# A change to a kernel

A Trainium2 kernel in raw Bass. Each change is traced through the code before it is run; then its result is given, and at the end why.

## The inputs

The reference program's inputs, by name, type and shape:

~~~text
x: float32 [12500, 128]
src: int32 [412500]
dst: int32 [412500]
edge_attr_32: float32 [412500, 32]
edge_weight: float32 [412500]
L0_gnn_w_in: float32 [128, 64]
L0_gnn_b_in: float32 [64]
L0_gnn_w_f1: float32 [32, 64]
L0_gnn_b_f1: float32 [64]
L0_gnn_w_f2: float32 [64, 64]
L0_gnn_b_f2: float32 [64]
L0_gnn_w_o1: float32 [64, 128]
L0_gnn_b_o1: float32 [128]
L0_gnn_w_o2: float32 [128, 128]
L0_gnn_b_o2: float32 [128]
L1_gnn_W: float32 [128, 128]
L1_gnn_b: float32 [128]
L1_gnn_gamma: float32 [128]
L1_gnn_beta: float32 [128]
~~~

## The kernel

This version passes the check below. Parts that the changes do not touch are left out, as marked.

~~~python
from contextlib import ExitStack
import concourse.bass as bass
from concourse import mybir
F32 = mybir.dt.float32
BF16 = mybir.dt.bfloat16
I32 = mybir.dt.int32
U32 = mybir.dt.uint32
ALU = mybir.AluOpType
ACT = mybir.ActivationFunctionType
AX = mybir.AxisListType
P = 128
N, E = 12500, 412500
D, F, R = 128, 64, 32
J = 8
GE = J * P
G = -(-E // GE)
SEEN = G * GE - E
GC = -(-G // P)
GPAD = 416
PAD_NODE = N
TRASH = N + 1
NT = 99 * P
K = 4
NP, NC = 125, 100
B = 4
NB = NC // B
BW = B * NP
LN_EPS = BN_EPS = 1e-5
ZERO_COLS = 1056
ZEROED = 48
WORK = 11808
def ready(g, depth):
    return g + 1 + depth
def free(g):
    return g + 1
def over(eng, n, body):
    with eng.Fori(0, n // 2) as i:
        body(2 * i, 0, i)
        body(2 * i + 1, 1, i)
    if n % 2:
        body(n - 1, 0, n // 2)
def pipelined(eng, n, first, step, last):
    first(0, 0, 0)
    with eng.Fori(0, n // 2) as i:
        step(2 * i, 0, i)
        step(2 * i + 1, 1, i)
    last(n - 1, 0, n // 2)
INPUTS = {"x": "x", "src": "src", "dst": "dst", "edge_attr": "edge_attr_32", "edge_weight": "edge_weight",
# ... lines 49 to 52 left out
class Memory:
    def __init__(self, nc, ctx):
        def sb(name, shape, dt=F32):
            return ctx.enter_context(nc.sbuf_tensor(name, shape, dt))
        self.h_tab = nc.dram_tensor("h_tab", [NT, F], F32)
        self.h_parts = nc.dram_tensor("h_parts", [NT, 3 * F], BF16)
        self.y_tab = nc.dram_tensor("y_tab", [NT, D], F32)
        self.agg_tab = [nc.dram_tensor(f"agg_tab{k}", [NT, F], F32) for k in range(K)]
        self.out_tab = [nc.dram_tensor(f"out_tab{k}", [NT, D], F32) for k in range(K)]
        self.src_hl = nc.dram_tensor("src_hl", [GC * P, 2, GE], BF16)
        self.dst_hl = nc.dram_tensor("dst_hl", [GC * P, 2, GE], BF16)
        self.deg_tab = nc.dram_tensor("deg_tab", [2, NT], F32)
        self.dinv_tab = nc.dram_tensor("dinv_tab", [N], F32)
# ... lines 66 to 79 left out
        self.winid = sb("winid", [P, GC * P])
        self.flag_i = sb("flag_i", [1, 1], I32)
        self.zeros = sb("zeros", [P, ZERO_COLS])
        self.w_in_s = sb("w_in_s", [D, F])
# ... lines 84 to 97 left out
        self.ps = ctx.enter_context(nc.psum_tensor("ps", [P, 8, 512], F32))
        self.xs_flat = self.xs.rearrange("p c d -> p (c d)")
        self.agg_added = [ctx.enter_context(nc.semaphore(f"agg_added{k}")) for k in range(K)]
        self.out_added = [ctx.enter_context(nc.semaphore(f"out_added{k}")) for k in range(K)]
def zero_table(eng, table, width, zeros, done):
    flat = table.rearrange("(p r) d -> p (r d)", p=P)
    per = NT * width // P // 3
    for t in range(3):
        n = per // ZERO_COLS
        eng.dma_start(flat[:, t * per:(t + 1) * per].rearrange("p (n c) -> p n c", n=n),
                      zeros[:, :].unsqueeze(1).to_broadcast([P, n, ZERO_COLS])).then_inc(done, 16)
def setup(nc, m, io):
# ... lines 110 to 127 left out
    spans = work[0:1, 5700:5700 + P]
    flag_f = work[0:1, 5900:5901]
    psT = [ps[:, 0, 0:BW], ps[:, 1, 0:BW]]
    psH = [ps[0:NP, 2, 0:B * F], ps[0:NP, 3, 0:B * F]]
# ... lines 132 to 134 left out
    with ExitStack() as ctx:
        def sem(name):
            return ctx.enter_context(nc.semaphore(name))
# ... lines 138 to 142 left out
        s_lim, s_limT, s_bc = sem("limits"), sem("limits_turned"), sem("bases_out")
        s_sp, s_fl, s_trash = sem("span_row"), sem("flag_steps"), sem("trash_set")
        s_xT, s_xTc, s_h, s_hb = sem("x_turned"), sem("xT_copied"), sem("h_made"), sem("h_biased")
        s_hst, s_hpad = [sem("h_stored0"), sem("h_stored1")], sem("h_pad_stored")
# ... lines 147 to 153 left out
        NW = 13
# ... lines 155 to 173 left out
            def store(q, s, turn):
                sp.wait_ge(s_split, 4 * q + 4)
                sp.dma_start(h_rows[:, bass.ds(q * (B * F), B * F)], hb[s]).then_inc(s_hst[s], 16)
                sp.dma_start(hp_rows[:, bass.ds(q * (B * 3 * F), B * 3 * F)],
                             hp[s].rearrange("p t n f -> p (t n f)")).then_inc(s_hst[s], 16)
            def load_x(q, s):
                sp.dma_start(xb[s], x_rows[:, bass.ds(q * (B * D), B * D)]).then_inc(s_xb[s], 16)
            def store_and_load(q, s, turn):
                store(q, s, turn)
                load_x(q + 2, s)
# ... lines 184 to 217 left out
            def copy(q, s, turn):
                act.wait_ge(s_xT, ready(q, 0))
                act.wait_ge(s_h, free(q))
                nc.scalar.copy(xT[s], psT[s]).then_inc(s_xTc, 1)
# ... lines 222 to 226 left out
        def _(pool):
# ... lines 228 to 241 left out
            for k in range(K):
                pool.wait_ge(m.agg_added[k], ZEROED)
        @block.tensor
        def _(pe):
# ... lines 246 to 272 left out
                for t in range(B):
                    tr = pe.transpose(psT[s][:, NP * t:NP * t + NP], xb[s][:, D * t:D * t + D],
                                      m.ident[0:NP, 0:NP])
                tr.then_inc(s_xT, 1)
                pe.wait_ge(s_xTc, ready(q, 2))
                pe.wait_ge(s_hb, free(q))
                for t in range(B):
                    mm = pe.matmul(psH[s][:, F * t:F * t + F], xT[s][:, NP * t:NP * t + NP], m.w_in_s[:, :],
                                   start=True, stop=True)
                mm.then_inc(s_h, 1)
            over(pe, NB, turn)
        @block.vector
        def _(dve):
            nc.vector.memset(m.w1_s[:, :, :], 0.0)
            nc.vector.memset(m.w2_s[:, :], 0.0)
            nc.vector.memset(m.zeros[:, :], 0.0).then_inc(s_const, 1)
            nc.vector.memset(ig["src"][:, (GC - 1) * GE:GC * GE], PAD_NODE).then_inc(s_pad, 1)
            nc.vector.memset(ig["dst"][:, (GC - 1) * GE:GC * GE], PAD_NODE).then_inc(s_pad, 1)
            nc.vector.memset(m.half[:, :], 0.5)
            nc.vector.memset(m.ones3[:, :], 1.0)
            nc.vector.memset(m.ones[:, :], 1.0).then_inc(s_const, 1)
            nc.vector.memset(m.split[:, :], 1.0).then_inc(s_const, 1)
            dve.wait_ge(s_const, 3)
            nc.vector.memset(m.split[0:1, :], float(P)).then_inc(s_const, 1)
            for a, name in enumerate(("src", "dst")):
                dve.wait_ge(s_idx[name], 48)
                nc.vector.tensor_copy(fg[name], ig[name]).then_inc(s_fg, 1)
            dve.wait_ge(s_fg, 2)
            v = fg["dst"].rearrange("p (c e) -> p c e", c=GC)
            nc.vector.tensor_reduce(lim[:, 0:GC], v, AX.X, ALU.min).then_inc(s_lim, 1)
            nc.vector.tensor_reduce(lim[:, GC:2 * GC], v, AX.X, ALU.max).then_inc(s_lim, 1)
            dve.wait_ge(s_lim, 2)
            nc.vector.tensor_tensor(lim[:, 2 * GC:3 * GC], lim[:, GC:2 * GC], lim[:, 0:GC],
                                    ALU.subtract).then_inc(s_lim, 1)
            dve.wait_ge(s_lim, 3)
            nc.vector.tensor_reduce(lim[:, 3 * GC:3 * GC + 1], lim[:, 2 * GC:3 * GC], AX.X, ALU.max).then_inc(s_lim, 1)
            n = 0
            for name in ("src", "dst"):
                o = cols[name].rearrange("p (g j) -> p j g", j=J)
                for c in range(GC):
                    ng = P if (c + 1) * P <= GPAD else GPAD - c * P
                    for jh in range(2):
                        dve.wait_ge(s_cols, n + 1)
                        nc.vector.tensor_copy(o[:, 4 * jh:4 * jh + 4, c * P:c * P + ng],
                                              psC[n % 2].rearrange("p (j g) -> p j g", j=4)[:, :, 0:ng]).then_inc(s_colsdone, 1)
                        n += 1
            dve.wait_ge(s_pool, 6)
            dve.wait_ge(s_colsdone, n)
            nc.vector.tensor_scalar(m.srcT[:, :], m.srcF[:, :], m.trash[:, 0:1], None, ALU.subtract).then_inc(s_srcT, 1)
            for n in range(2 * GC):
                name, c = ("src", "dst")[n // GC], n % GC
                piece = ig[name][:, c * GE:(c + 1) * GE]
                if n >= 1:
                    dve.wait_ge(s_hl, n)
                nc.vector.tensor_scalar(hi_i, piece, 7, None, ALU.logical_shift_right).then_inc(s_int, 1)
                nc.vector.tensor_scalar(lo_i, piece, P - 1, None, ALU.bitwise_and).then_inc(s_int, 1)
                dve.wait_ge(s_int, 2 * n + 2)
                if n >= 2:
                    dve.wait_ge(s_hlst[n % 2], 16 * (n // 2))
                nc.vector.tensor_copy(hl[n % 2][:, 0, :], hi_i)
                nc.vector.tensor_copy(hl[n % 2][:, 1, :], lo_i).then_inc(s_hl, 1)
            dve.wait_ge(s_limT, 2)
            nc.vector.tensor_copy(m.base_bc[:, :], psM).then_inc(s_bc, 1)
            nc.vector.tensor_copy(m.base_i[:, :], psM[0:1, :]).then_inc(s_bc, 1)
            nc.vector.tensor_scalar(work[:, 5950:5951], m.trash[:, 0:1], float(TRASH), None, ALU.subtract).then_inc(s_bc, 1)
            dve.wait_ge(s_bc, 3)
            nc.vector.tensor_scalar(m.winid[:, :], m.base_bc[:, :], work[:, 5950:5951], None, ALU.add).then_inc(s_bc, 1)
            nc.vector.tensor_reduce(flag_f, psS[0:1, 0:P], AX.X, ALU.max).then_inc(s_fl, 1)
            dve.wait_ge(s_fl, 1)
            nc.vector.tensor_scalar(m.flag_i[:, :], flag_f, float(P), None, ALU.is_lt).then_inc(s_fl, 1)
            dve.wait_ge(s_b2in, 16)
            nc.vector.tensor_copy(b2_high, b2_f).then_inc(s_b2, 1)
            dve.wait_ge(s_b2, 1)
            nc.vector.tensor_tensor(b2_rest, b2_f, b2_high, ALU.subtract).then_inc(s_b2, 1)
            nc.vector.tensor_scalar(b2_row, b2_high, m.ident[0:3, 0:1], None, ALU.mult).then_inc(s_b2, 1)
            dve.wait_ge(s_b2, 3)
            nc.vector.tensor_copy(b2_mid, b2_rest).then_inc(s_b2, 1)
            dve.wait_ge(s_b2, 4)
            nc.vector.tensor_tensor(b2_low, b2_rest, b2_mid, ALU.subtract).then_inc(s_b2, 1)
            nc.vector.scalar_tensor_tensor(b2_row, b2_mid, m.ident[0:3, 1:2], b2_row, ALU.mult, ALU.add).then_inc(s_b2, 1)
            dve.wait_ge(s_b2, 6)
            for j in range(J):
                nc.vector.scalar_tensor_tensor(m.b2_s[:, F * j:F * j + F], b2_low, m.ident[0:3, 2:3], b2_row,
                                               ALU.mult, ALU.add).then_inc(s_b2, 1)
            dve.sem_inc(s_hb, 2)
            dve.sem_inc(s_hst[0], 32)
            dve.sem_inc(s_hst[1], 32)
            dve.wait_ge(s_hl, 2 * GC)
            def bias(q, s, turn):
                dve.wait_ge(s_h, ready(q, 2))
                dve.wait_ge(s_hst[s], 32 * turn + 32)
                nc.vector.tensor_tensor(hb[s].rearrange("p (t f) -> p t f", t=B),
                                        psH[s].rearrange("p (t f) -> p t f", t=B),
                                        m.bin_s[0:NP, :].unsqueeze(1).to_broadcast([NP, B, F]), ALU.add).then_inc(s_hb, 1)
                dve.wait_ge(s_hb, ready(q, 2))
                h4, rest4 = (v.rearrange("p (t f) -> p t f", t=B) for v in (hb[s], h_rest))
                nc.vector.tensor_copy(hp[s][:, :, 0, :], h4).then_inc(s_split, 1)
                dve.wait_ge(s_split, 4 * q + 1)
                nc.vector.tensor_tensor(rest4, h4, hp[s][:, :, 0, :], ALU.subtract).then_inc(s_split, 1)
                dve.wait_ge(s_split, 4 * q + 2)
                nc.vector.tensor_copy(hp[s][:, :, 1, :], rest4).then_inc(s_split, 1)
                dve.wait_ge(s_split, 4 * q + 3)
                nc.vector.tensor_tensor(hp[s][:, :, 2, :], rest4, hp[s][:, :, 1, :], ALU.subtract).then_inc(s_split, 1)
            over(dve, NB, bias)
def filter_layer(nc, m, io):
    ps, work = m.ps, m.work
    def slots(at, width, n=2):
        return [work[:, at + width * s:at + width * s + width] for s in range(n)]
    attr = slots(0, J * R)
    weight = slots(512, J)
    srow = [v[0:2, :].bitcast(BF16) for v in slots(544, GE // 2)]
    drow = [v[0:2, :].bitcast(BF16) for v in slots(1568, GE // 2)]
    hwin = [v.bitcast(BF16) for v in slots(2640, 3 * F // 2)]
    attrT = work[:, 2832:3088]
    log1p = work[:, 3088:3600]
    relu = work[:, 3600:4112]
    hid = slots(4112, 512)
    pick = [v.bitcast(BF16) for v in slots(5136, J * P // 2)]
    same = [v.bitcast(BF16) for v in slots(7136, J * P // 2)]
    weighed = work[:, 8160:8672]
    msg = work[:, 8672:9184]
    parts = [v.bitcast(BF16) for v in slots(9184, 3 * J * F // 2)]
    summed = slots(10720, J * F)
    sidx = [v.bitcast(U32) for v in slots(11744, J)]
    earlier = slots(11760, J)
    first = work[:, 11776:11776 + J]
    count = slots(11784, 2)
    gidx = [v.bitcast(U32) for v in slots(11788, J)]
    grow = slots(5136, J * F)
    one_lo = work[:, 6160:6672].bitcast(BF16)
    one_hi = work[:, 6672:6672 + 396].bitcast(BF16)
    dst_i = work[:, 2592:2592 + J].bitcast(I32)
    lo_i = work[:, 2600:2600 + J].bitcast(I32)
    hi_i = work[:, 2608:2608 + J].bitcast(I32)
    lo_f = work[:, 2616:2616 + J]
    hi_f = work[:, 2624:2624 + J]
    NHI = NT // P
    deg_hl = work[0:NHI, 8160:8160 + P]
    degrow = m.arena[0:2, :]
# ... lines 412 to 419 left out
    with ExitStack() as ctx:
        def sem(name):
            return ctx.enter_context(nc.semaphore(name))
# ... lines 423 to 440 left out
        def load(sp, g, s, turn, windows, last=False):
            at = E - GE if last else g * GE
            sp.dma_start(attr[s], io["edge_attr"][bass.ds(at, GE), :].rearrange("(p j) r -> p (j r)", p=P)).then_inc(loaded[s], 16)
            sp.dma_start(weight[s], io["edge_weight"][bass.ds(at, GE)].rearrange("(p j) -> p j", p=P)).then_inc(loaded[s], 16)
            sp.dma_start(srow[s], m.src_hl[bass.ds(g, 1), :, :].rearrange("o t e -> (o t) e")).then_inc(loaded[s], 16)
            if windows:
                sp.dma_start(drow[s], m.dst_hl[bass.ds(g, 1), :, :].rearrange("o t e -> (o t) e")).then_inc(loaded[s], 16)
                base = sp.value_load(m.base_i[0:1, bass.ds(g, 1)], min_val=0, max_val=N)
                sp.dma_start(hwin[s], m.h_parts[bass.ds(base, P), :]).then_inc(loaded[s], 16)
        def loads(windows):
            return 16 * (5 if windows else 3)
        def sync_way(sp, windows):
            load(sp, 0, 0, 0, windows)
            load(sp, 1, 1, 0, windows)
            with sp.Fori(0, (G - 3) // 2) as i:
                for s in range(2):
                    sp.wait_ge(msg_done, 2 * i + s + 2)
                    load(sp, 2 * i + s + 2, s, i + 1, windows)
            sp.wait_ge(msg_done, G - 3 + 2)
            load(sp, G - 1, 0, 0, windows, last=True)
        @block.sync
        def _(sp):
            flag = sp.value_load(m.flag_i[0:1, 0:1], min_val=0, max_val=1)
            with sp.If(flag == 1):
                sync_way(sp, True)
# ... lines 466 to 487 left out
        def pick_half(pe, g, s, q):
            pe.wait_ge(pick_done, 2 * g + q + 1)
            pe.matmul(ps_dst, m.split[:, :], drow[s][:, 512 * q:512 * q + 512], start=True, stop=True).then_inc(dst_out, 1)
        def pe_front_b(pe, g, s, turn, windows):
            pe.wait_ge(attr_copied, ready(g, 1))
            for q in range(4):
                mm = pe.matmul(ps_hid[:, P * q:P * q + P], m.w1_s[:, q % 2, :], attrT[:, P * (q // 2):P * (q // 2) + P],
                               start=True, stop=True)
            mm.then_inc(hid_made, 1)
# ... lines 497 to 520 left out
        def pe_back_b(pe, g, s, turn, windows):
            pe.wait_ge(same_done, ready(g, 1))
            pe.wait_ge(low_done, ready(g, 1))
            pe.wait_ge(sum_copied, free(g))
            for j in range(J):
                for n in range(3):
                    at = J * F * n + F * j
                    mm = pe.matmul(ps_sum[:, F * j:F * j + F], same[s][:, P * j:P * j + P], parts[s][:, at:at + F],
                                   start=(n == 0), stop=(n == 2))
            mm.then_inc(sum_made, 1)
        def tensor_way(pe, windows):
            def first_(g, s, turn):
                pe_front_a(pe, g, s, turn, windows)
                pe_front_b(pe, g, s, turn, windows)
                if windows:
                    pick_half(pe, g, s, 1)
            def step(g, s, turn):
                n, ns, nturn = g + 1, 1 - s, turn + s
                pe_front_a(pe, n, ns, nturn, windows)
                pe_front_b(pe, n, ns, nturn, windows)
                pe_back_a(pe, g, s, turn, windows)
                if windows:
                    pick_half(pe, n, ns, 1)
                pe_back_b(pe, g, s, turn, windows)
            def last(g, s, turn):
                pe_back_a(pe, g, s, turn, windows)
                pe_back_b(pe, g, s, turn, windows)
            pipelined(pe, G, first_, step, last)
        @block.tensor
        def _(pe):
# ... lines 551 to 554 left out
            pe.sem_inc(deg_counted, 1)
            flag = pe.value_load(m.flag_i[0:1, 0:1], min_val=0, max_val=1)
            with pe.If(flag == 1):
                tensor_way(pe, True)
# ... lines 559 to 563 left out
        def act_front(act, g, s, turn):
            act.wait_ge(attr_turned, ready(g, 0))
            act.wait_ge(hid_made, free(g))
            nc.scalar.copy(attrT, ps_attr).then_inc(attr_copied, 1)
            act.wait_ge(hid_made, ready(g, 1))
            act.wait_ge(hid_done, free(g))
            nc.scalar.activation(log1p, ps_hid, ACT.Abs, bias=m.b1_s[:, 0:1]).then_inc(act_steps, 1)
            nc.scalar.activation(relu, ps_hid, ACT.Relu, bias=m.b1_s[:, 0:1])
            act.wait_ge(act_steps, 2 * g + 1)
            nc.scalar.activation(log1p, log1p, ACT.Exp, scale=-1.0).then_inc(act_steps, 1)
            act.wait_ge(act_steps, 2 * g + 2)
            nc.scalar.activation(log1p, log1p, ACT.Ln, scale=0.5, bias=m.half[:, 0:1]).then_inc(ln_made, 1)
        def act_back(act, g, s, turn):
            act.wait_ge(msg_done, ready(g, 1))
            act.wait_ge(sum_made, free(g))
            nc.scalar.copy(parts[s][:, 0:J * F], msg).then_inc(high_done, 1)
            act.wait_ge(rest_done, ready(g, 0))
            nc.scalar.copy(parts[s][:, J * F:2 * J * F], msg).then_inc(mid_done, 1)
            act.wait_ge(sum_made, ready(g, 2))
            for k in range(K):
                act.wait_ge(m.agg_added[k], 32 * g + ZEROED - 32)
            nc.scalar.copy(summed[s], ps_sum).then_inc(sum_copied, 1)
        @block.scalar
        def _(act):
            act.preload_act_table_set("natural_log_exp_and_others")
            act.sem_inc(attr_copied, 1)
            act.sem_inc(ln_made, 1)
            act.sem_inc(sum_copied, 1)
            def step(g, s, turn):
                act_front(act, g + 1, 1 - s, turn + s)
                act_back(act, g, s, turn)
            pipelined(act, G, lambda g, s, t: act_front(act, g, s, t), step, lambda g, s, t: act_back(act, g, s, t))
        def dve_pick(dve, g, s, q):
            if q == 0:
                dve.wait_ge(row_picked, free(g))
            dve.wait_ge(dst_out, 2 * g + q + 1)
            half = P // 2
            nc.vector.tensor_scalar(pick[s].rearrange("w (j e) -> w e j", j=J)[:, half * q:half * q + half, :],
                                    ps_dst.rearrange("w (e j) -> w e j", j=J), m.winid[:, bass.ds(g, 1)], 0.0,
                                    ALU.is_equal, ALU.add, accum_out=count[s][:, q:q + 1]).then_inc(pick_done, 1)
        def dve_onehots(dve, g, s):
            nc.vector.tensor_copy(dst_i, m.dstF[:, bass.ds(g * J, J)]).then_inc(digits, 1)
            dve.wait_ge(digits, 5 * g + 1)
            nc.vector.tensor_scalar(hi_i, dst_i, 7, None, ALU.logical_shift_right).then_inc(digits, 1)
            nc.vector.tensor_scalar(lo_i, dst_i, P - 1, None, ALU.bitwise_and).then_inc(digits, 1)
            dve.wait_ge(digits, 5 * g + 3)
            nc.vector.tensor_copy(hi_f, hi_i).then_inc(digits, 1)
# ... lines 611 to 618 left out
        def dve_front_a(dve, g, s, turn, windows):
            if windows:
                dve_pick(dve, g, s, 0)
            else:
                if not isinstance(g, int):
                    dve.wait_ge(msg_done, g)
                nc.vector.tensor_copy(gidx[s], m.dstF[:, bass.ds(g * J, J)]).then_inc(gidx_done, 1)
        def dve_same(dve, g, s, tiles):
            if 0 in tiles:
                dve.wait_ge(src_out, ready(g, 0))
                dve.wait_ge(sum_made, free(g))
            for j in tiles:
                mm = nc.vector.scalar_tensor_tensor(same[s][:, P * j:P * j + P], ps_src.rearrange("p (e j) -> p j e", j=J)[:, j, :],
                                                    m.srcF[:, bass.ds(g * J + j, 1)], m.below[:, :], ALU.is_equal, ALU.mult,
                                                    accum_out=earlier[s][:, j:j + 1])
            if J - 1 in tiles:
                mm.then_inc(same_done, 1)
        def dve_front_b(dve, g, s, turn, windows):
# ... lines 637 to 644 left out
            for k in range(K):
                dve.wait_ge(m.agg_added[k], 32 * g + ZEROED - 32)
            nc.vector.tensor_scalar(sidx[s], first, m.trash[:, 0:1], None, ALU.add).then_inc(idx_done, 1)
            dve.wait_ge(ln_made, ready(g, 1))
            dve.wait_ge(filt_made, free(g))
# ... lines 650 to 663 left out
        def dve_rest(dve, g, s):
            dve.wait_ge(high_done, ready(g, 0))
            nc.vector.tensor_tensor(msg, msg, parts[s][:, 0:J * F], ALU.subtract).then_inc(rest_done, 1)
        def dve_low(dve, g, s):
            dve.wait_ge(mid_done, ready(g, 0))
            nc.vector.tensor_tensor(parts[s][:, 2 * J * F:], msg, parts[s][:, J * F:2 * J * F], ALU.subtract).then_inc(low_done, 1)
        def dve_degrees(dve, g, windows):
            if windows:
                base = dve.value_load(m.base_i[0:1, bass.ds(g, 1)], min_val=0, max_val=N)
                dve.wait_ge(deg_turned, ready(g, 0))
                here = degrow[:, bass.ds(base, P)]
                nc.vector.tensor_tensor(here, here, ps_deg, ALU.add).then_inc(deg_added, 1)
                dve.wait_ge(deg_added, ready(g, 1))
        def vector_way(dve, windows):
            def first_(g, s, turn):
                dve_front_a(dve, g, s, turn, windows)
                dve_same(dve, g, s, range(J))
                dve_front_b(dve, g, s, turn, windows)
            def step(g, s, turn):
                n, ns, nturn = g + 1, 1 - s, turn + s
                dve_front_a(dve, n, ns, nturn, windows)
                dve_back(dve, g, s, turn, windows)
                dve_same(dve, n, ns, range(0, J // 2))
                dve_rest(dve, g, s)
                dve_same(dve, n, ns, range(J // 2, J))
                dve_degrees(dve, g, windows)
                dve_low(dve, g, s)
                dve_front_b(dve, n, ns, nturn, windows)
            def last(g, s, turn):
                dve_back(dve, g, s, turn, windows)
                dve_rest(dve, g, s)
                dve_degrees(dve, g, windows)
                dve_low(dve, g, s)
            pipelined(dve, G, first_, step, last)
        @block.vector
        def _(dve):
# ... lines 700 to 706 left out
            dve.wait_ge(deg_added, 1)
            flag = dve.value_load(m.flag_i[0:1, 0:1], min_val=0, max_val=1)
            with dve.If(flag == 1):
                vector_way(dve, True)
# ... lines 711 to 717 left out
        def gather(pool, g, s, turn):
            pool.wait_ge(gidx_done, ready(g, 0))
            if not isinstance(g, int):
                pool.wait_ge(msg_done, g)
            pool.sem_inc(pool_turn, 1)
            for j in range(J):
                nc.gpsimd.indirect_dma_start(
                    out=grow[s][:, F * j:F * j + F], out_offset=None, in_=m.h_tab[:, :],
                    in_offset=bass.IndirectOffsetOnAxis(ap=gidx[s][:, j:j + 1], axis=0)).then_inc(gathered[s], 16)
        def scatter(pool, g, s, turn):
            pool.wait_ge(idx_done, ready(g, 0))
            pool.wait_ge(sum_copied, ready(g, 1))
            for j in range(J):
                k = j % K
                pool.wait_ge(m.agg_added[k], 32 * g + 16 * (j // K) + ZEROED)
                pool.sem_inc(pool_turn, 1)
                nc.gpsimd.indirect_dma_start(
                    out=m.agg_tab[k][:, :], out_offset=bass.IndirectOffsetOnAxis(ap=sidx[s][:, j:j + 1], axis=0),
                    in_=summed[s][:, F * j:F * j + F], in_offset=None,
                    compute_op=ALU.add).then_inc(m.agg_added[k], 16)
        @block.gpsimd
        def _(pool):
            flag = pool.value_load(m.flag_i[0:1, 0:1], min_val=0, max_val=1)
            with pool.If(flag == 1):
                over(pool, G, lambda g, s, turn: scatter(pool, g, s, turn))
            with pool.Else():
                def step(g, s, turn):
                    gather(pool, g + 1, 1 - s, turn + s)
                    scatter(pool, g, s, turn)
                pipelined(pool, G, lambda g, s, t: gather(pool, g, s, t), step, lambda g, s, t: scatter(pool, g, s, t))
            for k in range(K):
                pool.wait_ge(m.agg_added[k], 32 * G + ZEROED)
def layer_norm_stats(nc, dve, m, work_at, steps, waited, base, q, s, mv):
    dve.sem_inc(waited, 1)
# ... lines 752 to 763 left out
def node_update(nc, m, io):
# ... lines 765 to 771 left out
    LN_AT = 5632
# ... lines 773 to 786 left out
    with ExitStack() as ctx:
        def sem(name):
            return ctx.enter_context(nc.semaphore(name))
# ... lines 790 to 805 left out
            def load(q, s, turn):
                sp.wait_ge(agg_sum, free(q))
                for k in range(K):
                    sp.dma_start(tabs[s][:, B * F * k:B * F * k + B * F],
                                 m.agg_tab[k][0:N, :].rearrange("(p c) d -> p (c d)", p=NP)[:, bass.ds(q * (B * F), B * F)]
                                 ).then_inc(tabs_in[s], 16)
# ... lines 812 to 814 left out
            def store(q, s, turn):
                sp.wait_ge(y_scaled, ready(q, 1))
                sp.dma_start(m.y_tab[0:N, :].rearrange("(p c) d -> p (c d)", p=NP)[:, bass.ds(q * (B * D), B * D)],
                             yb[s]).then_inc(y_stored[s], 16)
# ... lines 819 to 827 left out
            def turn_agg(q, s):
                pe.wait_ge(agg_sum, ready(q, 2))
                pe.wait_ge(agg_copied, free(q))
                for t in range(B):
                    tr = pe.matmul(ps_a[s][:, NP * t:NP * t + NP], agg[s][:, F * t:F * t + F], m.ident[0:NP, 0:NP],
                                   start=True, stop=True)
                tr.then_inc(agg_turned, 1)
            def hidden(q, s):
                pe.wait_ge(agg_copied, ready(q, 2))
                pe.wait_ge(ln_made, free(q))
                pe.matmul(ps_h[s], m.wo1_s[:, :], aggT[s], start=True, stop=True).then_inc(hid_made, 1)
            def output(q, s):
                pe.wait_ge(hid_done, ready(q, 1))
                pe.wait_ge(res_done, free(q))
                pe.matmul(ps_o[s], m.ones[:, 0:NP], m.bo2_s[:, :], start=True, stop=False, skip_group_check=True)
                for t in range(B):
                    mm = pe.matmul(ps_o[s][:, D * t:D * t + D], hid[s][:, NP * t:NP * t + NP], m.wo2_s[:, :],
                                   start=False, stop=(t == B - 1), skip_group_check=True)
                mm.then_inc(out_made, 1)
            def first(q, s, turn):
                turn_agg(q, s)
                hidden(q, s)
            def step(q, s, turn):
                turn_agg(q + 1, 1 - s)
                hidden(q + 1, 1 - s)
                output(q, s)
# ... lines 854 to 857 left out
            def turn_x(q, s):
                pe.wait_ge(x_done, ready(q, 0))
                pe.wait_ge(xT_copied, free(q))
                for t in range(B):
                    tr = pe.transpose(ps_xT[s][:, NP * t:NP * t + NP], xn[s][:, D * t:D * t + D],
                                      m.ident[0:NP, 0:NP])
                tr.then_inc(x_turned, 1)
            def times_w(q, s):
                pe.wait_ge(xT_copied, ready(q, 2))
                if not isinstance(q, int):
                    pe.wait_ge(y_scaled, q)
                for t in range(B):
                    mm = pe.matmul(ps_y[s][:, D * t:D * t + D], xT[s][:, NP * t:NP * t + NP], m.W_s[:, :],
                                   start=True, stop=True)
                mm.then_inc(y_made, 1)
            def turn_y(q, s):
                pe.wait_ge(y_scaled, ready(q, 1))
                pe.wait_ge(yT_copied, free(q))
                for t in range(B):
                    tr = pe.transpose(ps_yT[s][:, NP * t:NP * t + NP], yb[s][:, D * t:D * t + D], m.ident[0:NP, 0:NP])
                tr.then_inc(y_turned, 1)
            def first_y(q, s, turn):
                turn_x(q, s)
                times_w(q, s)
            def step_y(q, s, turn):
                turn_x(q + 1, 1 - s)
                times_w(q + 1, 1 - s)
                turn_y(q, s)
            pipelined(pe, NB, first_y, step_y, lambda q, s, turn: turn_y(q, s))
        @block.gpsimd
        def _(pool):
            pool.sem_inc(x_kept, 2)
            def keep(q, s, turn):
                pool.wait_ge(x_done, ready(q, 0))
                pool.sem_inc(x_seen, 1)
                nc.gpsimd.tensor_copy(m.xs_flat[:, bass.ds(q * (B * D), B * D)], xn[s]).then_inc(x_kept, 1)
            over(pool, NB, keep)
# ... lines 895 to 901 left out
            def step(q, s, turn):
                act.wait_ge(agg_turned, ready(q, 2))
                act.wait_ge(hid_made, free(q))
                nc.scalar.copy(aggT[s], ps_a[s]).then_inc(agg_copied, 1)
                act.wait_ge(hid_made, ready(q, 2))
                act.wait_ge(hid_done, free(q))
                nc.scalar.activation(log1p, ps_h[s], ACT.Abs, bias=m.bo1_s[:, 0:1]).then_inc(act_steps, 1)
                nc.scalar.activation(relu, ps_h[s], ACT.Relu, bias=m.bo1_s[:, 0:1])
                act.wait_ge(act_steps, 2 * q + 1)
                nc.scalar.activation(log1p, log1p, ACT.Exp, scale=-1.0).then_inc(act_steps, 1)
                act.wait_ge(act_steps, 2 * q + 2)
                nc.scalar.activation(log1p, log1p, ACT.Ln, scale=0.5, bias=m.half[:, 0:1]).then_inc(ln_made, 1)
# ... lines 914 to 921 left out
            def step_y(q, s, turn):
                act.wait_ge(x_turned, ready(q, 2))
                act.wait_ge(y_made, free(q))
                nc.scalar.copy(xT[s], ps_xT[s]).then_inc(xT_copied, 1)
                act.wait_ge(y_made, ready(q, 2))
                act.wait_ge(y_stored[s], 16 * turn + 16)
                act.wait_ge(y_turned, free(q))
                for t in range(B):
                    last = nc.scalar.activation(yb[s][:, D * t:D * t + D], ps_y[s][:, D * t:D * t + D], ACT.Copy,
                                                scale=m.dinv[:, bass.ds(q * B + t, 1)])
                last.then_inc(y_scaled, 1)
            over(act, NB, step_y)
        @block.vector
        def _(dve):
# ... lines 936 to 943 left out
            def sum_tables(q, s, turn):
                dve.wait_ge(tabs_in[s], 16 * K * (turn + 1))
                dve.wait_ge(agg_turned, free(q))
                nc.vector.tensor_reduce(agg[s], tabs[s].rearrange("p (k n) -> p n k", k=K), AX.X,
                                        ALU.add).then_inc(agg_sum, 1)
            def add_hidden(q, s, turn):
                dve.wait_ge(ln_made, ready(q, 2))
                dve.wait_ge(out_made, free(q))
                nc.vector.tensor_tensor(hid[s], relu, log1p, ALU.add).then_inc(hid_done, 1)
            def residual(q, s, turn):
                dve.wait_ge(out_made, ready(q, 2))
                here = m.xs_flat[:, bass.ds(q * (B * D), B * D)]
                nc.vector.tensor_tensor(here, here, ps_o[s], ALU.add).then_inc(res_done, 1)
                dve.wait_ge(res_done, ready(q, 2))
                layer_norm_stats(nc, dve, m, LN_AT, steps, waited, 3 * q, q, s, mv)
            def first(q, s, turn):
                sum_tables(q, s, turn)
                add_hidden(q, s, turn)
            def step(q, s, turn):
                sum_tables(q + 1, 1 - s, turn + s)
                add_hidden(q + 1, 1 - s, turn + s)
                residual(q, s, turn)
            pipelined(dve, NB, first, step, residual)
            dve.wait_ge(steps, 3 * NB)
            mvv = mv.rearrange("p (c s) -> p c s", s=2)
            nc.vector.tensor_scalar(var, mvv[:, :, 1], LN_EPS, None, ALU.add).then_inc(var_done, 1)
            dve.wait_ge(std_done, 1)
            nc.vector.reciprocal(rstd, rstd).then_inc(rstd_done, 1)
            dve.wait_ge(rstd_done, 1)
            dve.sem_inc(yT_copied, 2)
            def norm(q, s, turn):
                dve.wait_ge(x_kept, free(q))
                dve.wait_ge(x_turned, free(q))
                for t in range(B):
                    here = m.xs_flat[:, bass.ds(q * (B * D) + t * D, D)]
                    last = nc.vector.tensor_scalar(xn[s][:, D * t:D * t + D], here, mv[:, bass.ds(q * (2 * B) + 2 * t, 1)],
                                                   rstd[:, bass.ds(q * B + t, 1)], ALU.subtract, ALU.mult)
                last.then_inc(x_done, 1)
            def keep_yT(q, s, turn):
                dve.wait_ge(y_turned, ready(q, 2))
                nc.vector.tensor_copy(rows[:, bass.ds(q * B, B), :], ps_yT[s].rearrange("f (t p) -> f t p", t=B)).then_inc(yT_copied, 1)
            def step_y(q, s, turn):
                norm(q + 1, 1 - s, turn)
                keep_yT(q, s, turn)
            pipelined(dve, NB, norm, step_y, keep_yT)
def graph_layer(nc, m, io):
    ps, work = m.ps, m.work
    def slots(at, width):
        return [work[:, at + width * s:at + width * s + width] for s in range(2)]
# ... lines 993 to 1010 left out
    with ExitStack() as ctx:
        def sem(name):
            return ctx.enter_context(nc.semaphore(name))
# ... lines 1014 to 1022 left out
        def gather(pool, g, s, turn, used):
            pool.wait_ge(gidx_done, ready(g, 0))
            pool.wait_ge(used, free(g))
            pool.sem_inc(pool_turn, 1)
            for j in range(J):
                nc.gpsimd.indirect_dma_start(
                    out=grow[s][:, D * j:D * j + D], out_offset=None, in_=m.y_tab[:, :],
                    in_offset=bass.IndirectOffsetOnAxis(ap=gidx[s][:, j:j + 1], axis=0)).then_inc(gathered[s], 16)
        def scatter(pool, g, s, turn):
            pool.wait_ge(idx_done, ready(g, 0))
            pool.wait_ge(sum_copied, ready(g, 1))
            for j in range(J):
                k = j % K
                pool.wait_ge(m.out_added[k], 32 * g + 16 * (j // K) + ZEROED)
                pool.sem_inc(pool_turn, 1)
                nc.gpsimd.indirect_dma_start(
                    out=m.out_tab[k][:, :], out_offset=bass.IndirectOffsetOnAxis(ap=sidx[s][:, j:j + 1], axis=0),
                    in_=summed[s][:, D * j:D * j + D], in_offset=None,
                    compute_op=ALU.add).then_inc(m.out_added[k], 16)
        @block.gpsimd
        def _(pool):
            flag = pool.value_load(m.flag_i[0:1, 0:1], min_val=0, max_val=1)
            with pool.If(flag == 1):
                over(pool, G, lambda g, s, turn: gather(pool, g, s, turn, win_made))
            with pool.Else():
                for k in range(K):
                    zero_table(pool, m.out_tab[k], D, m.zeros, m.out_added[k])
                def step(g, s, turn):
                    gather(pool, g + 1, 1 - s, turn + s, sum_made)
                    scatter(pool, g, s, turn)
                pipelined(pool, G, lambda g, s, turn: gather(pool, g, s, turn, sum_made), step,
                          lambda g, s, turn: scatter(pool, g, s, turn))
                for k in range(K):
                    pool.wait_ge(m.out_added[k], 32 * G + ZEROED)
                pool.sem_inc(all_added, 1)
            pool.wait_ge(pool_turn, G)
        @block.tensor
        def _(pe):
            pe.sem_inc(win_made, 2)
            pe.sem_inc(sum_made, 2)
            flag = pe.value_load(m.flag_i[0:1, 0:1], min_val=0, max_val=1)
            with pe.If(flag == 1):
                def window(g, s, turn):
                    pe.wait_ge(gathered[s], 128 * turn + 128)
                    pe.wait_ge(pick_done, ready(g, 0))
                    pe.wait_ge(win_added, free(g))
                    for j in range(J):
                        mm = pe.matmul(ps_win[s], grow[s][:, D * j:D * j + D], pick[s][:, P * j:P * j + P],
                                       start=(j == 0), stop=(j == J - 1))
                    mm.then_inc(win_made, 1)
                over(pe, G, window)
            with pe.Else():
                def spread(g, s, turn):
                    pe.wait_ge(loaded[s], 16 * turn + 16)
                    pe.wait_ge(same_done, free(g))
                    for q in range(2):
                        mm = pe.matmul(ps_dst[:, 512 * q:512 * q + 512], m.split[:, :], drow[s][:, 512 * q:512 * q + 512],
                                       start=True, stop=True)
                    mm.then_inc(dst_out, 1)
                def sums(g, s, turn):
                    pe.wait_ge(same_done, ready(g, 1))
                    pe.wait_ge(gathered[s], 128 * turn + 128)
                    pe.wait_ge(sum_copied, free(g))
                    for j in range(J):
                        mm = pe.matmul(ps_sum[:, D * j:D * j + D], same[s][:, P * j:P * j + P], grow[s][:, D * j:D * j + D],
                                       start=True, stop=True)
                    mm.then_inc(sum_made, 1)
                def step(g, s, turn):
                    spread(g + 1, 1 - s, turn + s)
                    sums(g, s, turn)
                pipelined(pe, G, spread, step, sums)
                with pe.Fori(0, NB) as q:
                    pe.wait_ge(tot_done, q + 1)
                    for t in range(B):
                        tr = pe.transpose(ps_tot[:, NP * t:NP * t + NP], total[:, D * t:D * t + D], m.ident[0:NP, 0:NP])
                    tr.then_inc(tot_turned, 1)
            pe.wait_ge(gathered[0], 128)
        @block.sync
        def _(sp):
            flag = sp.value_load(m.flag_i[0:1, 0:1], min_val=0, max_val=1)
            with sp.If(flag == 0):
                def load(g, s, turn):
                    sp.wait_ge(same_done, g)
                    sp.dma_start(drow[s], m.dst_hl[bass.ds(g, 1), :, :].rearrange("o t e -> (o t) e")).then_inc(loaded[s], 16)
                sp.dma_start(drow[0], m.dst_hl[0, :, :]).then_inc(loaded[0], 16)
                sp.dma_start(drow[1], m.dst_hl[1, :, :]).then_inc(loaded[1], 16)
                with sp.Fori(0, (G - 3) // 2) as i:
                    load(2 * i + 2, 0, None)
                    load(2 * i + 3, 1, None)
                load(G - 1, 0, None)
                sp.wait_ge(all_added, 1)
                with sp.Fori(0, NB) as q:
                    sp.wait_ge(tot_added, q + 1)
                    for k in range(K):
                        sp.dma_start(tabs[:, B * D * k:B * D * k + B * D],
                                     m.out_tab[k][0:N, :].rearrange("(p c) d -> p (c d)", p=NP)[:, bass.ds(q * (B * D), B * D)]
                                     ).then_inc(tabs_in, 16)
            with sp.Else():
                sp.sem_inc(all_added, 1)
            sp.wait_ge(all_added, 1)
        @block.scalar
        def _(act):
            flag = act.value_load(m.flag_i[0:1, 0:1], min_val=0, max_val=1)
            with act.If(flag == 0):
                act.sem_inc(sum_copied, 1)
                def copy(g, s, turn):
                    act.wait_ge(sum_made, ready(g, 2))
                    for k in range(K):
                        act.wait_ge(m.out_added[k], 32 * g + ZEROED - 32)
                    nc.scalar.copy(summed[s], ps_sum).then_inc(sum_copied, 1)
                over(act, G, copy)
            with act.Else():
                act.sem_inc(all_added, 1)
            act.wait_ge(all_added, 1)
        def same_rows(dve, g, s):
            dve.wait_ge(dst_out, ready(g, 0))
            dve.wait_ge(sum_made, free(g))
            for j in range(J):
                mm = nc.vector.scalar_tensor_tensor(same[s][:, P * j:P * j + P], ps_dst.rearrange("p (e j) -> p j e", j=J)[:, j, :],
                                                    m.dstF[:, bass.ds(g * J + j, 1)], m.below[:, :], ALU.is_equal, ALU.mult,
                                                    accum_out=earlier[s][:, j:j + 1])
            mm.then_inc(same_done, 1)
            nc.vector.tensor_scalar(dstT, m.dstF[:, bass.ds(g * J, J)], m.trash[:, 0:1], None, ALU.subtract).then_inc(dstT_done, 1)
            dve.wait_ge(same_done, ready(g, 1))
            dve.wait_ge(dstT_done, ready(g, 0))
            nc.vector.scalar_tensor_tensor(first, earlier[s], 1.0, dstT, ALU.is_equal, ALU.mult).then_inc(first_done, 1)
            dve.wait_ge(first_done, ready(g, 0))
            for k in range(K):
                dve.wait_ge(m.out_added[k], 32 * g + ZEROED - 32)
            nc.vector.tensor_scalar(sidx[s], first, m.trash[:, 0:1], None, ALU.add).then_inc(idx_done, 1)
        def indices(dve, g, s, turn, used):
            dve.wait_ge(used, free(g))
            nc.vector.tensor_copy(gidx[s], m.srcF[:, bass.ds(g * J, J)]).then_inc(gidx_done, 1)
        @block.vector
        def _(dve):
            dve.sem_inc(win_added, 2)
            dve.sem_inc(same_done, 1)
            flag = dve.value_load(m.flag_i[0:1, 0:1], min_val=0, max_val=1)
            with dve.If(flag == 1):
                def front(g, s, turn):
                    indices(dve, g, s, turn, win_made)
                    nc.vector.tensor_scalar(place[s], m.dstF[:, bass.ds(g * J, J)], m.base_bc[:, bass.ds(g, 1)], None,
                                            ALU.subtract).then_inc(place_done, 1)
                    dve.wait_ge(place_done, ready(g, 0))
                    dve.wait_ge(win_made, free(g))
                    nc.vector.tensor_tensor(pick[s].rearrange("p (j w) -> p j w", j=J),
                                            m.iota_w[:, :].unsqueeze(1).to_broadcast([P, J, P]),
                                            place[s].unsqueeze(2).to_broadcast([P, J, P]), ALU.is_equal).then_inc(pick_done, 1)
                def back(g, s, turn):
                    base = dve.value_load(m.base_i[0:1, bass.ds(g, 1)], min_val=0, max_val=N)
                    dve.wait_ge(win_made, ready(g, 2))
                    here = m.arena[:, bass.ds(base, P)]
                    nc.vector.tensor_tensor(here, here, ps_win[s], ALU.add).then_inc(win_added, 1)
                    dve.wait_ge(win_added, ready(g, 2))
                def step(g, s, turn):
                    front(g + 1, 1 - s, turn + s)
                    back(g, s, turn)
                pipelined(dve, G, front, step, back)
            with dve.Else():
                def gfront(g, s, turn):
                    indices(dve, g, s, turn, sum_made)
                    same_rows(dve, g, s)
                over(dve, G, gfront)
                dve.sem_inc(tot_added, 1)
                with dve.Fori(0, NB) as q:
                    dve.wait_ge(tabs_in, q * (16 * K) + 16 * K)
                    nc.vector.tensor_reduce(total, tabs.rearrange("p (k n) -> p n k", k=K), AX.X, ALU.add).then_inc(tot_done, 1)
                    dve.wait_ge(tot_turned, q + 1)
                    here = rows[:, bass.ds(q * B, B), :]
                    nc.vector.tensor_tensor(here, here, ps_tot.rearrange("f (t p) -> f t p", t=B), ALU.add).then_inc(tot_added, 1)
            dve.wait_ge(gidx_done, G)
def norm_and_store(nc, m, io):
    ps, work = m.ps, m.work
    drow = [work[0:1, 512 * s:512 * s + BW] for s in range(2)]
    stats = work[:, 1024:1024 + 6 * NB]
    mean_var = work[:, 1200:1202]
    std, scale, shift = work[:, 1202:1203], work[:, 1203:1204], work[:, 1204:1205]
    var_eps, mean_scale = work[:, 1205:1206], work[:, 1206:1207]
    turned = [work[:, 1536 + 512 * s:1536 + 512 * s + BW] for s in range(2)]
    LN_AT = 2600
    mv = work[0:NP, 2700:2700 + 2 * NC]
    rstd = work[0:NP, 2900:2900 + NC]
    var = work[0:NP, 3000:3000 + NC]
    ps_d = [ps[:, s, 0:BW] for s in range(2)]
    ps_r = [ps[0:NP, 2 + s, :] for s in range(2)]
    rows = m.arena[:, 0:N].rearrange("f (p c) -> f c p", c=NC)
    with ExitStack() as ctx:
        def sem(name):
            return ctx.enter_context(nc.semaphore(name))
        row_in = [sem("dinv_row0"), sem("dinv_row1")]
        spread, scaled, bn_steps, bn_agg = sem("dinv_spread"), sem("sums_scaled"), sem("bn_steps"), sem("bn_aggregated")
        bn_std, bn_ready = sem("bn_std"), sem("bn_ready")
        relu_done, turned_back, res_done, steps = sem("relu_done"), sem("turned_back"), sem("residual2"), sem("ln2_steps")
        waited = sem("ln2_waited")
        var_done, std_done, rstd_done, x_done, stored = (
            sem("var2_done"), sem("std2_done"), sem("rstd2_done"), sem("x2_done"), sem("out_stored"))
        block = ctx.enter_context(nc.Block())
        @block.sync
        def _(sp):
            def load(q, s, turn):
                sp.wait_ge(spread, free(q))
                sp.dma_start(drow[s], m.dinv_tab[bass.ds(q * BW, BW)].rearrange("(o n) -> o n", o=1)).then_inc(row_in[s], 16)
            over(sp, NB, load)
            flat = io["out"].rearrange("(p c) d -> p (c d)", p=NP)
            with sp.Fori(0, NB) as q:
                sp.wait_ge(x_done, q + 1)
                sp.dma_start(flat[:, bass.ds(q * (B * D), B * D)], m.xs_flat[:, bass.ds(q * (B * D), B * D)]).then_inc(stored, 16)
            sp.wait_ge(stored, 16 * NB)
        @block.tensor
        def _(pe):
            pe.sem_inc(spread, 2)
            def row(q, s, turn):
                pe.wait_ge(row_in[s], 16 * turn + 16)
                pe.wait_ge(scaled, free(q))
                pe.matmul(ps_d[s], m.ones[:, :], drow[s], start=True, stop=True).then_inc(spread, 1)
            over(pe, NB, row)
            pe.sem_inc(turned_back, 2)
            def back(q, s, turn):
                pe.wait_ge(relu_done, ready(q, 0))
                pe.wait_ge(res_done, free(q))
                for t in range(B):
                    tr = pe.transpose(ps_r[s][:, D * t:D * t + D], turned[s][:, NP * t:NP * t + NP], m.ident[:, :])
                tr.then_inc(turned_back, 1)
            over(pe, NB, back)
        @block.scalar
        def _(act):
            act.wait_ge(bn_agg, 2)
            nc.scalar.activation(std, var_eps, ACT.Sqrt).then_inc(bn_std, 1)
            act.wait_ge(bn_ready, 4)
            def normed(q, s, turn):
                act.wait_ge(turned_back, free(q))
                nc.scalar.activation(turned[s].rearrange("f (t p) -> f t p", t=B), rows[:, bass.ds(q * B, B), :], ACT.Relu,
                                     bias=shift, scale=scale).then_inc(relu_done, 1)
            over(act, NB, normed)
            act.wait_ge(var_done, 1)
            nc.scalar.activation(rstd, var, ACT.Sqrt).then_inc(std_done, 1)
        @block.vector
        def _(dve):
            dve.sem_inc(scaled, 2)
            def scale_sums(q, s, turn):
                here = m.arena[:, bass.ds(q * BW, BW)]
                dve.wait_ge(spread, ready(q, 2))
                nc.vector.tensor_tensor(here, here, ps_d[s], ALU.mult).then_inc(scaled, 1)
                dve.wait_ge(scaled, ready(q, 2))
                nc.vector.tensor_scalar(here, here, m.gbb[:, 0:1], None, ALU.add).then_inc(bn_steps, 1)
                dve.wait_ge(bn_steps, 2 * q + 1)
                dve.sem_inc(waited, 1)
                nc.vector.bn_stats(stats[:, bass.ds(q * 6, 6)], here).then_inc(bn_steps, 1)
# ... lines 1271 to 1273 left out
            dve.wait_ge(bn_agg, 1)
            nc.vector.tensor_scalar(var_eps, mean_var[:, 1:2], BN_EPS, None, ALU.add).then_inc(bn_agg, 1)
            dve.wait_ge(bn_std, 1)
            nc.vector.reciprocal(std, std).then_inc(bn_ready, 1)
# ... lines 1278 to 1284 left out
            def residual(q, s, turn):
                dve.wait_ge(turned_back, ready(q, 2))
                here = m.xs_flat[:, bass.ds(q * (B * D), B * D)]
                nc.vector.tensor_tensor(here, here, ps_r[s], ALU.add).then_inc(res_done, 1)
                dve.wait_ge(res_done, ready(q, 2))
                layer_norm_stats(nc, dve, m, LN_AT, steps, waited, 3 * q, q, s, mv)
            over(dve, NB, residual)
            dve.wait_ge(steps, 3 * NB)
            nc.vector.tensor_scalar(var, mv.rearrange("p (c s) -> p c s", s=2)[:, :, 1], LN_EPS, None, ALU.add).then_inc(var_done, 1)
            dve.wait_ge(std_done, 1)
            nc.vector.reciprocal(rstd, rstd).then_inc(rstd_done, 1)
# ... lines 1296 to 1302 left out
def program(nc, io):
    with ExitStack() as ctx:
        m = Memory(nc, ctx)
        setup(nc, m, io)
        filter_layer(nc, m, io)
        node_update(nc, m, io)
        graph_layer(nc, m, io)
        norm_and_store(nc, m, io)
def kernel(**inputs):
# ... lines 1312 to 1316 left out
    for name, given in INPUTS.items():
        a = np.ascontiguousarray(inputs[given])
        arrays[f"in_{name}"] = a
        io[name] = nc.dram_tensor(f"in_{name}", a.shape, mybir.dt.from_np(a.dtype), kind="ExternalInput").ap()
    io["out"] = nc.dram_tensor("out", (N, D), F32, kind="ExternalOutput").ap()
# ... lines 1322 to 1325 left out
~~~

## The check

Each version is built for the chip and then run in the instruction-level simulator with its race detector on. The run must end, and the outputs must be finite and agree with the reference within bounds. A version can fail by a data race, a semaphore race, a deadlock, NaN or inf, wrong values, a read of memory that it has not written, or a refusal by the build. The simulator fills memory that was never written with NaN and refuses most reads of bytes that still belong to an earlier tile.

## Change 1, to the kernel above

~~~diff
--- before.py
+++ after.py
@@ -339,7 +339,7 @@
             nc.vector.tensor_scalar(m.winid[:, :], m.base_bc[:, :], work[:, 5950:5951], None, ALU.add).then_inc(s_bc, 1)
             nc.vector.tensor_reduce(flag_f, psS[0:1, 0:P], AX.X, ALU.max).then_inc(s_fl, 1)
             dve.wait_ge(s_fl, 1)
-            nc.vector.tensor_scalar(m.flag_i[:, :], flag_f, float(P), None, ALU.is_lt).then_inc(s_fl, 1)
+            nc.vector.tensor_scalar(m.flag_i[:, :], flag_f, 0.0, None, ALU.is_lt).then_inc(s_fl, 1)
             dve.wait_ge(s_b2in, 16)
             nc.vector.tensor_copy(b2_high, b2_f).then_inc(s_b2, 1)
             dve.wait_ge(s_b2, 1)
@@ -1125,6 +1125,8 @@
             flag = act.value_load(m.flag_i[0:1, 0:1], min_val=0, max_val=1)
             with act.If(flag == 0):
                 act.sem_inc(sum_copied, 1)
+                for k in range(K):
+                    act.wait_ge(m.out_added[k], ZEROED)
                 def copy(g, s, turn):
                     act.wait_ge(sum_made, ready(g, 2))
                     for k in range(K):
@@ -1182,6 +1184,8 @@
                 def gfront(g, s, turn):
                     indices(dve, g, s, turn, sum_made)
                     same_rows(dve, g, s)
+                for k in range(K):
+                    dve.wait_ge(m.out_added[k], ZEROED)
                 over(dve, G, gfront)
                 dve.sem_inc(tot_added, 1)
                 with dve.Fori(0, NB) as q:
~~~

### Trace

1. Hunks.
 - Hunk 1, `setup`, vector: the `is_lt` threshold that makes `m.flag_i` goes from `float(P)` to `0.0`.
 - Hunk 2, `graph_layer`, scalar, flag 0 branch: waits of `m.out_added[k]` for `ZEROED` (48), k = 0..3, before `copy`.
 - Hunk 3, `graph_layer`, vector, `Else`: the same four waits before `over(dve, G, gfront)`.

2. Hunk 1. `flag_f` is the maximum over spans, and each span is a max minus a min from `lim`, so it is at least 0. `is_lt` 0.0 gives 0 on every input. The operand is an fp32 immediate, the output is written before `s_fl` as before, and 0 lies inside `max_val=1`. Every engine reads the same `m.flag_i`, so all take the general way: there is no split of branches between engines.

3. Does the general way of `filter_layer` balance? G = 403. `gather` waits `gidx_done` g+1 and, past g = 0, `msg_done` g. `act_back` shows message g at count g+2, so count g means message g-2 is made and slot s is free. `scatter` g waits `agg_added` 32g+48, then 32g+64: each accumulate into one table follows the full count of the last. Zeroing of `agg_tab` is closed in setup by `pool.wait_ge(m.agg_added[k], ZEROED)`. `dve_back`, `dve_onehots` and the other unprinted parts cannot be judged.

4. Do the fallback overlays collide? `grow` covers 5136..6160, `one_lo` 6160..6672, `one_hi` 6672..7068, and `same` starts at 7136. `dst_i` starts at 2592, where the second `drow` slot ends; `hi_f` ends at 2632, before `hwin` at 2640. They are disjoint.

5. Hunks 2 and 3: who raises `out_added`? In the pool's `Else`, `zero_table` puts three DMAs of 16 on each k. The old first wait, 32·0+48-32 = 16, could be met while these three are in flight, by increments from different DMAs. The Trainium skill's DMA page says an intermediate value does not tell which bytes have landed. The new wait asks for the full 48, so the later waits of 16 and 48 (g = 0, 1) are already met.

6. Can a scatter add to the count before the new waits pass? Scatter 0 needs `idx_done` 1, issued by vector after its waits, and `sum_copied` 2, issued by scalar after its waits. Thus only zeroing can reach 48 there.

7. Do the new waits form a cycle? The pool issues all twelve zeroing DMAs before its first `gather`, which is the first to wait on `gidx_done`. Zeroing needs only `m.zeros`, written in setup. `per` is 12672·128/128/3 = 4224 = 4·1056, exact. Scalar's `sem_inc(sum_copied, 1)` precedes its waits and tensor's pre-increments are independent. No cycle.

8. Steady state of the graph layer. g = 0: `spread` needs `same_done` 1 (preset); `same_rows` makes it 2; `sums` needs 2 and `sum_copied` 1; `sum_made` becomes 3; `copy` waits 3; scatter waits `sum_copied` 2. g = 2: scalar and vector wait 80 = 48+32, so scatter 0 has released `summed[0]` and `sidx[0]`. g = 402: the wait is 12880, scatter 400 done; the pool ends at 12944 = 32·403+48.

9. Row loads: `load(g)` waits `same_done` g, so rows g-2 are finished with. Fori covers g = 2..401, then 402 goes into slot 0. `loaded[0]` gets 202 loads, matching turn 201.

10. Totals: `all_added` comes only from the pool on this branch. Sync waits for it, then `tot_added` q+1; tables reach 64(q+1); `total` is reused only after `tot_turned`. The next reduce also follows the loads gated by `tot_added`, so `ps_tot` is drained first. `rows` accumulates once per q.

11. Values: repeated destinations go through `first` to the trash rows, one per partition; the skill's DMA page says repeated scatter rows lose addends. Only the row with `earlier` equal to 1 lands at its node, and TRASH = 12501 lies outside the `0:N` that is read back. The sums match what the window way adds.

12. Forecast: no fault found in printed lines. The riskiest access is the first `out_added` wait against zeroing in flight; it is closed by `dve.wait_ge(m.out_added[k], ZEROED)` and its scalar twin. Residual doubt sits in unprinted parts of the general way, which now runs everywhere. A pass is expected.

Verdict before the run: it passes the check (chance of passing: 77 in 100).

### Result

The version passed the check.

## Why change 1 passed

A near version failed with a semaphore race:

~~~text
SemaphoreRace: DVE (I-4148) waits for semaphore $104 out_added0 >= 16, which can be met by Pool (I-3402) (incremented it to 16) and also by Pool (I-3404) (incremented it to 48): on hardware the wait may pass after either.
~~~

From that version to this one:

~~~diff
--- before.py
+++ after.py
@@ -1126,4 +1126,6 @@
             with act.If(flag == 0):
                 act.sem_inc(sum_copied, 1)
+                for k in range(K):
+                    act.wait_ge(m.out_added[k], ZEROED)
                 def copy(g, s, turn):
                     act.wait_ge(sum_made, ready(g, 2))
@@ -1183,4 +1185,6 @@
                     indices(dve, g, s, turn, sum_made)
                     same_rows(dve, g, s)
+                for k in range(K):
+                    dve.wait_ge(m.out_added[k], ZEROED)
                 over(dve, G, gfront)
                 dve.sem_inc(tot_added, 1)
~~~

The new threshold, `flag_f, 0.0, None, ALU.is_lt`, gives flag 0 because a maximum of spans cannot lie below 0, so every engine takes the general way. There the pool zeroes `m.out_tab[k]` with three DMAs per table, each doing `.then_inc(done, 16)` on `m.out_added[k]`.

The weak place is the first loop wait, `32 * g + ZEROED - 32`. At g = 0 it asks for 16, while the count climbs 16, 32, 48 from DMAs whose increments nothing orders against each other.

The near version differs only by the two added wait loops. Its message names that place: DVE waits for `out_added0 >= 16`, which I-3402 (to 16) or I-3404 (to 48) can meet. With `dve.wait_ge(m.out_added[k], ZEROED)` and the scalar twin, all three increments are needed first, so the later 16 is already met. Scatter 0 cannot add before both engines have waited.

The rule behind the message, for DMAs that each add 16 as here: an increment that a wait did not count, and that its engine does not already know, must be ordered after the wait or after the increments that the wait counted. The DMA page agrees that an intermediate count does not tell which bytes landed. The same loop waits stand in the passing kernel, where likely `float(P)` gave flag 1 and this branch did not run. In `filter_layer`, the setup wait for `ZEROED` protects the like-shaped waits.

On a chip. No chip run of this version is shown, and a pass in the simulator leaves that open.

The trace in hindsight. Step 5 decided it: the first wait was 48 - 32 = 16 while three DMAs of 16 were in flight, and the new wait asks for 48. Step 6 supplied the rest, since scatter 0 needs `idx_done` 1 and `sum_copied` 2, both issued after the new waits. The sums recount: 80, 12880, 12944 and 202 loads.

Steps 2, 3 and 11 touch left-out lines (how `psS` is filled, `dve_back`, what `m.below` holds); the passing run settles for the simulator the doubt of step 12 about the general way. The message shows only DVE on `out_added0`; that the other tables had the same fault is likely, not run.

To carry over. When a change sends a run down another branch, check the first-trip value of each wait whose semaphore is raised there by several DMAs ordered neither after one another nor after the wait: it should ask for their full total, or its engine should already know that total, as here after the waits for 48 on three DMAs of 16.
